# A change to a kernel

A Trainium2 kernel in raw Bass. Each change is traced through the code before it is run; then its result is given, and at the end why.

## The kernel

This version passes the check below. Parts that the changes do not touch are left out, as marked.

~~~python
from contextlib import ExitStack
import concourse.bass as bass
from concourse import mybir
F32 = mybir.dt.float32
F32R = mybir.dt.float32r
BF16 = mybir.dt.bfloat16
I32 = mybir.dt.int32
U32 = mybir.dt.uint32
ET = mybir.EngineType
ALU = mybir.AluOpType
ACT = mybir.ActivationFunctionType
AX = mybir.AxisListType
P = 128
BANK = 512
TAPS = 4
TOP_K = 2
LN_EPS = 1e-5
RMS_EPS = 1.1920929e-07
# ... lines 19 to 21 left out
class Queue:
    def __init__(self, name, counts):
        self.name, self.steps, self.seen, self.counts = name, [], {}, counts
    def put(self, make, after=(), signal=None, by=1):
        waits = []
        for done in after:
            if done is not None and self.seen.get(done[0], 0) < done[1]:
                self.seen[done[0]] = done[1]
                waits.append(done)
        token = None
        if signal is not None:
            self.counts[signal] = self.counts.get(signal, 0) + by
            token = (signal, self.counts[signal])
        self.steps.append((waits, make, signal, by))
        return token
    def play(self, engine, semaphores):
        for waits, make, signal, by in self.steps:
# ... lines 39 to 41 left out
            if signal is not None:
                made.then_inc(semaphores[signal], by)
class Ring:
    def __init__(self, buffers):
        self.buffers, self.free, self.at = buffers, [()] * len(buffers), -1
    def take(self):
        self.at = (self.at + 1) % len(self.buffers)
        return self.at, self.buffers[self.at], self.free[self.at]
def mamba_moe(nc, xT_d, x_d, w_in_d, conv_w_d, conv_b_d, norm_w_d, w_out_d, dt_bias_d, a_log_d,
              d_skip_d, router_d, rms_w_d, w1_d, w2_d, out_d):
    D = xT_d.shape[0]
    TOK = xT_d.shape[1]
    NB = 8
    NC = TOK // P
    CPB = NC // NB
    NT = NC // 4
    TPB = NT // NB
    NH = dt_bias_d.shape[1]
    DI = norm_w_d.shape[1] * P
    HD = DI // NH
    NBLK = conv_b_d.shape[1]
    NE = w1_d.shape[1] // (2 * P)
    NR = router_d.shape[1]
    HB = 2
    W = 4 * P
    REGION = TOK + P
# ... lines 68 to 73 left out
    with ExitStack() as ctx:
        def sb(name, shape, dt=F32):
            return ctx.enter_context(nc.sbuf_tensor(name, shape, dt))
# ... lines 77 to 79 left out
        conv_w = sb("conv_w", [P, NBLK, TAPS])
        conv_b = sb("conv_b", [P, NBLK])
# ... lines 82 to 85 left out
        d_skip = sb("d_skip", [P, NH])
# ... lines 87 to 90 left out
        ident = sb("ident", [P, P])
        upto = sb("upto", [P, P])
# ... lines 93 to 99 left out
        expert_no_i = sb("expert_no_i", [P, NR], I32)
        first_row = sb("first_row", [P, NR])
        a_rate = sb("a_rate", [P, NH])
        dt = sb("dt", [P, NC, NH])
        a_log_step = sb("a_log_step", [P, NC, NH])
        a_hi = sb("a_hi", [P, NC, NH], F32R)
        a_lo = sb("a_lo", [P, NC, NH], F32R)
# ... lines 107 to 124 stand in the diff
        xend = [sb(f"xend{i}", [P, DI]) for i in range(2)]
        xskip = sb("xskip", [P, DI])
        state = [sb(f"state{i}", [P, DI]) for i in range(2)]
        state_kept = sb("state_kept", [P, DI])
        y_carried = sb("y_carried", [P, DI])
        y_inside = sb("y_inside", [P, DI])
        g = [sb(f"g{i}", [P, DI]) for i in range(3)]
        squares = Ring([sb(f"squares{i}", [P, DI], BF16) for i in range(2)])
        g_ss = sb("g_ss", [P, NC])
        g_rs = sb("g_rs", [P, NC])
        gT = [sb(f"gT{i}", [P, DI // P, P]) for i in range(2)]
        bn = sb("bn", [P, NC, 6])
        mv = sb("mv", [P, NC, 2])
        rstd = sb("rstd", [P, NC])
        x_ss = sb("x_ss", [P, NC])
        x_ms = sb("x_ms", [P, NC])
        x_rs = sb("x_rs", [P, NC])
        x_rq = sb("x_rq", [P, NC])
        ROW = D + 1
        rows = [sb(f"rows{i}", [P, TOP_K, 4, ROW]) for i in range(2)]
# ... lines 145 to 162 left out
        banks = [ctx.enter_context(nc.psum_tensor(f"bank{i}", [P, BANK], F32)) for i in range(8)]
        act_banks, dve_banks = Ring(banks[0:3]), Ring(banks[3:6])
        proj_bank, down_bank = banks[6], banks[7]
        bank_free = {"proj": (), "down": ()}
        GROUPS = SLOT_TILES // 4
        spare = xT[:]
        def carve(n):
            nonlocal spare
            got, spare = spare[:, 0:n], spare[:, n:]
            return got
        slots_in = [carve(4 * ROW).rearrange("p (n d) -> p n d", n=4) for _ in range(5)]
# ... lines 174 to 179 stand in the diff
        def load(q, dst, src, signal):
            return q.put(lambda e: e.dma_start(dst, src), signal=signal, by=16)
        w1_v = w1_d.rearrange("p (e f) -> p e f", e=NE)
        w2_v = w2_d.rearrange("p (e k f) -> p e k f", e=NE, k=HB)
        xT_in = [None] * NB
        x_in = [None] * NB
        w_in_in = load(sp, w_in[:], w_in_d, "w_in_loaded")
        span = CPB * P
# ... lines 188 to 203 left out
        def const(make, after=()):
# ... lines 205 to 208 left out
        for buf in xdt:
            const(lambda e, buf=buf: e.memset(buf[:, DI:], 0.0))
        for buf in chosen:
            const(lambda e, buf=buf: e.memset(buf[:, 4, :], 0.0))
        const(lambda e: e.affine_select(out=upto[:], in_=ones[:], compare_op=ALU.is_ge, fill=0.0, base=0,
                                        pattern=[[1, P]], channel_multiplier=-1), [m1])
# ... lines 215 to 225 left out
        consts = const(lambda e: e.tensor_copy(first_row[:], expert_no_i[:]), [iota_done])
        c1 = dve.put(lambda e: e.tensor_copy(ones_b[:], ones[:]), [consts], "consts_cast")
        c2 = dve.put(lambda e: e.tensor_copy(beyond_r[:], beyond[:]), [consts], "consts_cast")
# ... lines 229 to 237 left out
        def steps_of(c0, c1):
            n = c1 - c0
            bias = dt_bias[:].unsqueeze(1).to_broadcast([P, 4, NH])
            for q0 in range(c0, c1, 4):
                i, bank, free = dve_banks.take()
                for c in range(q0, q0 + 4):
                    made = pe.put(lambda e, c=c, bank=bank: e.matmul(bank[:, c % 4 * P:(c % 4 + 1) * P], xT[:, c * P:(c + 1) * P],
# ... lines 245 to 249 left out
            cut = slice(c0, c1)
# ... lines 251 to 265 left out
            d = dve.put(lambda e: e.tensor_tensor(al, t, rates, ALU.mult), [d, rate], "dt")
            d = dve.put(lambda e: e.tensor_scalar(al, al, A_FLOOR, None, ALU.max), [d], "dt")
            d = dve.put(lambda e: e.tensor_copy(a_hi[:, cut, :], al), [d], "dt")
            d = dve.put(lambda e: e.tensor_tensor(a_lo[:, cut, :], al, a_hi[:, cut, :].bitcast(F32), ALU.subtract), [d], "dt")
            for lhs, dst in ((upto, into), (beyond, outof), (ones, whole)):
                i, bank, free = act_banks.take()
                s_ps = bank[:, 0:n * NH]
                m = pe.put(lambda e, lhs=lhs, s_ps=s_ps: e.matmul(s_ps, lhs[:], a_log_step[:, cut, :].rearrange("p c h -> p (c h)"), start=True, stop=True),
                           [d, consts, *free], "chunk_sums")
# ... lines 275 to 293 stand in the diff
            return a
        raw_free = {}
# ... lines 296 to 302 stand in the diff
            if t % TPB == 0:
                halo = pool.put(lambda e: e.memset(r[:, 0:TAPS - 1], 0.0), free_r, "halo")
            else:
                halo = pool.put(lambda e: e.tensor_copy(r[:, 0:TAPS - 1], tail[:, k, :]), [*free_r, tail_done[k]], "halo")
            i, bank, free = act_banks.take()
# ... lines 308 to 323 stand in the diff
            s = c % len(zs)
            m = pe.put(lambda e: e.matmul(bank[:, 0:DI], xT[:, c * P:(c + 1) * P], w_in[:, 0:DI], start=True, stop=True),
                       [xT_in[c // CPB], w_in_in, *free], "z")
            a = act.put(lambda e: e.activation(zs[s][:], bank[:, 0:DI], ACT.Silu), [m, zs_free[s]], "z_silu")
            act_banks.free[i] = (a,)
            return a
        free_xb, free_gram, free_mix, free_xdt, free_xend, free_xskip, free_y = ([()] * 2 for _ in range(7))
        state_done = {}
        state_read = {}
        g_free = [()] * len(g)
        heads = lambda ap: ap.rearrange("p (h e) -> p h e", h=NH)
        per_head = lambda s: s.unsqueeze(2).to_broadcast([P, NH, HD])
        def sum_squares(dst, src, after):
            i, buf, free = squares.take()
# ... lines 338 to 488 stand in the diff
                m = pe.put(lambda e, k=k: e.transpose(bank[:, k * P:(k + 1) * P], rows[t % 2][:, 0, k, 0:D], ident[:]), [xn_done[t], *free], "xnT")
            a = act.put(lambda e: e.activation(xnT[t % 3][:], bank[:], ACT.Copy), [m, *xnT_free[t % 3]], "xnT_copied")
            act_banks.free[i] = (a,)
            rows_free[t % 2] = (m,)
            expert_in[t] = a
        def route(t):
            c0, cut = 4 * t, slice(4 * t, 4 * t + 4)
# ... lines 496 to 504 stand in the diff
                d = dve.put(lambda e, c=c: e.max_index(top_i[:, c, :], top_v[:, c0 + c, :], logits[:, c0 + c, :]), [d, row_seen[0]], "top")
            d = dve.put(lambda e: e.tensor_copy(top_f[:], top_i[:, :, 0:TOP_K]), [d], "top")
            for k in range(TOP_K):
                d = dve.put(lambda e, k=k: e.tensor_tensor(hot[:, k], expert_no[:].unsqueeze(1).to_broadcast([P, 4, NR]), top_f[:, :, k:k + 1].to_broadcast([P, 4, NR]), ALU.is_equal), [d, consts], "hot")
            ch = chosen[t % 2]
            logits_done[t] = dve.put(lambda e: e.tensor_tensor(ch[:, 0:4, :], hot[:, 0], hot[:, 1], ALU.add), [d, ranked[0]], "hot")
        row_seen = [None]
# ... lines 512 to 524 stand in the diff
            dve_banks.free[i] = (dn,)
            next_done[0] = dn
            for k in range(TOP_K):
                d2 = dve.put(lambda e, k=k: e.tensor_tensor(row_hot[:, k], hot[:, k], row_of[:], ALU.mult), [d, row_seen[0]], "rows")
            d = dve.put(lambda e: e.tensor_reduce(row_f[:], row_hot[:].rearrange("p k c r -> p (k c) r"), AX.X, ALU.add), [d2], "rows")
            d = dve.put(lambda e: e.tensor_copy(row_u[t % 2][:], row_f[:]), [d, *row_u_free[t % 2]], "rows")
            row_seen[0] = d
            for k in range(TOP_K):
                for c in range(4):
                    s = pool.put(lambda e, k=k, c=c: e.indirect_dma_start(dispatched, bass.IndirectOffsetOnAxis(ap=row_u[t % 2][:, 4 * k + c:4 * k + c + 1], axis=0), rows[t % 2][:, k, c, :], None),
                                 [d, *last_scatter[t]], f"dispatched{t % 2}", 16)
            rows_free[t % 2] = (*rows_free[t % 2], s)
            row_u_free[t % 2] = (s,)
            last_scatter[t] = s
# ... lines 539 to 541 left out
        def scale_w1(w1, nos, loaded):
            for n, k in enumerate(nos):
                made = dve.put(lambda e, n=n, k=k: e.tensor_scalar(w1[:, n], w1[:, n], rms_w[:, k:k + 1], None, ALU.mult), [loaded, rms_w_in], "w1_scaled")
# ... lines 545 to 556 left out
        def shared_down(t, c):
            n = (NE - NR) * HB
            for u in range(n):
                e_no, k = divmod(u, HB)
                m = pe.put(lambda e, u=u, e_no=e_no, k=k: e.matmul(down_bank[:, c * P:(c + 1) * P], hid[(4 * t + u) % len(hid)][:, c * P:(c + 1) * P], w2_shared[:, e_no, k, :], start=(u == 0), stop=(u == n - 1)),
                           [hid_done[t], w2_in, *bank_free["down"]], "down")
            if c == 3:
                for u in range(n):
                    hid_free[(4 * t + u) % len(hid)] = (m,)
                acc_done[t] = dve.put(lambda e: e.tensor_tensor(x[:, 4 * t:4 * t + 4, :], down_bank[:].rearrange("p (c d) -> p c d", c=4), x[:, 4 * t:4 * t + 4, :], ALU.add), [m, *last_xn[t]], "shared_added")
                bank_free["down"] = (acc_done[t],)
        def gate_weights():
            best = top_v[:, :, 0:1]
            d = dve.put(lambda e: e.tensor_tensor(gexp[:], logits[:], best.to_broadcast([P, NC, NR]), ALU.subtract), [logits_done[NT - 1]], "gate")
            d = dve.put(lambda e: e.tensor_tensor(pick_v[:], top_v[:, :, 0:TOP_K], best.to_broadcast([P, NC, TOP_K]), ALU.subtract), [], "gate")
            a = act.put(lambda e: e.activation(gexp[:], gexp[:], ACT.Exp), [d], "gate_exp")
            a = act.put(lambda e: e.activation(pick_v[:], pick_v[:], ACT.Exp), [], "gate_exp")
            d = dve.put(lambda e: e.tensor_reduce(gsum[:], gexp[:], AX.X, ALU.add), [a], "gate")
            d = dve.put(lambda e: e.reciprocal(gsum[:], gsum[:]), [d], "gate")
            d = dve.put(lambda e: e.tensor_tensor(pick_v[:], pick_v[:], gsum[:].unsqueeze(2).to_broadcast([P, NC, TOP_K]), ALU.mult), [d], "gate")
            d = dve.put(lambda e: e.tensor_reduce(gden[:], pick_v[:], AX.X, ALU.add), [d], "gate")
            d = dve.put(lambda e: e.tensor_scalar(gden[:], gden[:], GATE_EPS, None, ALU.add), [d], "gate")
# ... lines 579 to 599 stand in the diff
            now = next_row[NT % 2]
            d0 = dve.put(lambda e: e.tensor_tensor(fill_row[:], now[:], first_row[:], ALU.add), [next_done[0]], "table")
            for n in range(NR):
                filled = pool.put(lambda e, n=n: e.indirect_dma_start(dispatched, bass.IndirectOffsetOnAxis(ap=fill_row[:, n:n + 1], axis=0), filler[:], None), [d0], "filled", 16)
            d = dve.put(lambda e: e.scalar_tensor_tensor(end_row[:], expert_no[:], -float(REGION), now[:], ALU.mult, ALU.add), [d0], "table")
            d = dve.put(lambda e: e.tensor_scalar(count_i[:], end_row[:], float(P - 1), None, ALU.add), [d], "table")
            d = dve.put(lambda e: e.tensor_scalar(count_i[:], count_i[:], P.bit_length() - 1, None, ALU.arith_shift_right), [d], "table")
            d = dve.put(lambda e: e.tensor_copy(tiles_of[:], count_i[:]), [d], "table")
            d = dve.put(lambda e: e.tensor_tensor(lower[:], expert_no[:].unsqueeze(1).to_broadcast([P, NR, NR]), expert_no[:].unsqueeze(2).to_broadcast([P, NR, NR]), ALU.is_lt), [d], "table")
# ... lines 609 to 629 left out
        def load_regs(q, engine, name, table, n, after):
            def make(e):
                hi = NR - 1 if name == "expert" else NR * REGION
                _, vals = nc.values_load_multi_w_load_instructions(table[n // 8:n // 8 + 1, 0:8], engines=(engine,), min_val=0, max_val=hi, skip_runtime_bounds_check_because="worked out from counts")
# ... lines 634 to 678 left out
        def routed_down(gr, tab):
# ... lines 680 to 682 left out
            for n in range(4 * gr, 4 * gr + 4):
                n2, j = n // 2, n % 4
                hb = n2 % len(hidden_r)
                for k in range(HB):
                    at = (n % 2 * HB + k) * P
# ... lines 688 to 701 left out
        def gather(t, done):
            b = t % len(picked)
            for k in range(TOP_K):
                src = returned[k * TOK + t * W:k * TOK + (t + 1) * W, :].rearrange("(c p) d -> p c d", p=P)
                s = sp.put(lambda e, k=k, src=src: e.dma_start(picked[b][:, k], src), [*done, *picked_free[b]], f"picked{b}", 16)
            picked_done[t] = s
        def finish(t, gate):
            b = t % len(picked)
            for k in range(TOP_K):
                for c in range(4 * t, 4 * t + 4):
# ... lines 712 to 776 stand in the diff
        for gr in range(4):
            fetch(gr, tab)
        turn_slots(0)
        for n in range(4):
            pick_w1(n, tab)
# ... lines 782 to 789 left out
                routed_hidden(2 * gr + 2)
                routed_hidden(2 * gr + 3)
            tails[gr % len(slots_out)] = routed_down(gr, tab)
            if gr + 4 < GROUPS:
                fetch(gr + 4, tab)
# ... lines 795 to 808 stand in the diff
        @block.sync
        def _(e):
            sp.play(e, semaphores)
        @block.scalar
        def _(e):
            act.play(e, semaphores)
        @block.vector
        def _(e):
            dve.play(e, semaphores)
        @block.gpsimd
        def _(e):
            pool.play(e, semaphores)
        @block.tensor
        def _(e):
            pe.play(e, semaphores)
def kernel(**inputs):
# ... lines 825 to 834 left out
    def rows(v):
# ... lines 836 to 861 left out
    got = r.results[0]["out_dram"]
    return np.ascontiguousarray(got.transpose(1, 0, 2)).reshape(nb, length, d)
~~~

## The check

Each version is built for the chip and then run in the instruction-level simulator with its race detector on. The run must end, and the outputs must be finite and agree with the reference within bounds. A version can fail by a data race, a semaphore race, a deadlock, NaN or inf, wrong values, a read of memory that it has not written, or a refusal by the build. The simulator fills memory that was never written with NaN and refuses most reads of bytes that still belong to an earlier tile.

## Change 1, to the kernel above

~~~diff
--- before.py
+++ after.py
@@ -107,18 +107,17 @@
         into = sb("into", [P, NC, NH])
         outof = sb("outof", [P, NC, NH])
         whole = sb("whole", [P, NC, NH])
-        arow = [[sb(f"arow{i}_{n}", [P, NH, P], F32R) for n in ("hi", "lo")] for i in range(2)]
-        decay_area = sb("decay_area", [P, CPB + 3, NH, P])
-        decay = [decay_area[:, i] for i in range(CPB + 3)]
+        arow = [[sb(f"arow{i}_{n}", [P, NH, P], F32R) for n in ("hi", "lo")] for i in range(4)]
+        decay_area = sb("decay_area", [P, 7, NH, P])
+        decay = [decay_area[:, i] for i in range(7)]
         w1_routed = decay_area[:].rearrange("p n h i -> p (n h i)")[:, 0:NR * HB * P].rearrange("p (e f) -> p e f", e=NR)
-        gexp = decay_area[:].rearrange("p n h i -> p (n h i)")[:, NR * HB * P:NR * HB * P + NC * NR].rearrange("p (c r) -> p c r", c=NC)
         raw = [sb(f"raw{i}", [P, TAPS - 1 + W]) for i in range(3)]
         tail = sb("tail", [P, NBLK, TAPS - 1])
         xbcT_area = sb("xbcT_area", [P, 2, NBLK, W])
         xbcT = [xbcT_area[:, i] for i in range(2)]
         w2_routed = xbcT_area[:].rearrange("p n k i -> p (n k i)")[:, 0:NR * HB * D].rearrange("p (e f) -> p e f", e=NR)
         zs = [sb(f"zs{i}", [P, DI]) for i in range(4)]
-        xb = [sb(f"xb{i}", [P, DI + P]) for i in range(2)]
+        xb = [sb(f"xb{i}", [P, DI + P]) for i in range(4)]
         gram = [sb(f"gram{i}", [P, P]) for i in range(2)]
         mix = [sb(f"mix{i}", [P, NH, P]) for i in range(2)]
         xdt = [sb(f"xdt{i}", [P, DI + HD]) for i in range(2)]
@@ -174,6 +173,7 @@
         slotsT = [carve(W) for _ in range(2)]
         w1_now = [carve(HB * P) for _ in range(4)]
         slots_out = [carve(W) for _ in range(3)]
+        gexp = carve(NC * NR).rearrange("p (c r) -> p c r", c=NC)
         hidden_r = [hid[i][:] for i in range(4)]
         spare = xT[:]
         picked = [carve(TOP_K * W).rearrange("p (k c d) -> p k c d", k=TOP_K, c=4) for n in range(4)]
@@ -275,19 +275,21 @@
                 a = act.put(lambda e, dst=dst, s_ps=s_ps: e.activation(dst[:, cut, :].rearrange("p c h -> p (c h)"), s_ps, ACT.Exp), [m], "chunk_decays")
                 act_banks.free[i] = (a,)
             return d, a
-        arow_free = [None, None]
+        arow_free = [None] * len(arow)
         decay_free = [None] * len(decay)
-        def decays_of(c, steps):
-            bufs, slot = arow[c % 2], c % len(decay)
-            for buf, part in zip(bufs, (a_hi, a_lo)):
-                one = pool.put(lambda e, buf=buf, part=part: e.tensor_tensor(buf[:], upto[:].unsqueeze(1).to_broadcast([P, NH, P]),
-                                                                             part[:, c, :].bitcast(F32).unsqueeze(2).to_broadcast([P, NH, P]), ALU.mult),
-                               [steps[0], consts, arow_free[c % 2]], "arow")
+        arow_done = {}
+        def arows_of(c, steps):
+            for buf, part in zip(arow[c % len(arow)], (a_hi, a_lo)):
+                arow_done[c] = pool.put(lambda e, buf=buf, part=part: e.tensor_tensor(buf[:], upto[:].unsqueeze(1).to_broadcast([P, NH, P]),
+                                                                                      part[:, c, :].bitcast(F32).unsqueeze(2).to_broadcast([P, NH, P]), ALU.mult),
+                                        [steps[0], consts, arow_free[c % len(arow)]], "arow")
+        def decays_of(c):
+            slot = c % len(decay)
             i, bank, free = act_banks.take()
-            for n, buf in enumerate(bufs):
+            for n, buf in enumerate(arow[c % len(arow)]):
                 m = pe.put(lambda e, n=n, buf=buf: e.matmul(bank[:], beyond_r[:], buf[:].rearrange("p h i -> p (h i)"), start=(n == 0), stop=(n == 1)),
-                           [one, c2, *free], "segment_sums")
-            arow_free[c % 2] = m
+                           [arow_done[c], c2, *free], "segment_sums")
+            arow_free[c % len(arow)] = m
             a = act.put(lambda e: e.activation(decay[slot].rearrange("p h i -> p (h i)"), bank[:], ACT.Exp),
                         [m, decay_free[slot]], "decays")
             act_banks.free[i] = (a,)
@@ -296,7 +298,8 @@
         tail_done = {}
         xbc_done = {}
         xbc_read = {}
-        def conv_of(u):
+        conv_in, conv_sum = {}, {}
+        def conv_project(u):
             t, k = divmod(u, NBLK)
             b, r, o = t // TPB, raw[u % len(raw)], xbcT[t % 2]
             free_r = raw_free.get(u - len(raw), ())
@@ -308,16 +311,24 @@
             m = pe.put(lambda e: e.matmul(bank[:], w_in[:, DI + k * P:DI + (k + 1) * P], xT[:, t * W:(t + 1) * W], start=True, stop=True),
                        [xT_in[b], w_in_in, *free], "xbc")
             a = act.put(lambda e: e.activation(r[:, TAPS - 1:], bank[:], ACT.Copy), [m, *free_r], "xbc_raw")
+            a2 = act.put(lambda e: e.activation(o[:, k, :], bank[:], ACT.Identity, scale=conv_w[:, k, 0:1], bias=conv_b[:, k:k + 1]),
+                         [conv_w_in, conv_b_in, xbc_read.get((t - 2, k))], "xbc_raw")
+            act_banks.free[i] = (a2,)
+            conv_in[u] = (a, a2, halo)
+        def conv_taps(u):
+            t, k = divmod(u, NBLK)
+            r, o = raw[u % len(raw)], xbcT[t % 2]
+            a, d, halo = conv_in[u]
             tail_done[k] = pool.put(lambda e: e.tensor_copy(tail[:, k, :], r[:, W:W + TAPS - 1]), [a, halo], "tail")
-            a = act.put(lambda e: e.activation(o[:, k, :], bank[:], ACT.Identity, scale=conv_w[:, k, 0:1], bias=conv_b[:, k:k + 1]),
-                        [conv_w_in, conv_b_in, xbc_read.get((t - 2, k))], "xbc_raw")
-            act_banks.free[i] = (a,)
-            d = a
             for n in range(TAPS - 1):
                 d = dve.put(lambda e, n=n: e.scalar_tensor_tensor(o[:, k, :], r[:, n:n + W], conv_w[:, k, TAPS - 1 - n:TAPS - n], o[:, k, :], ALU.mult, ALU.add),
                             [d, halo], "conv")
             raw_free[u] = (d, tail_done[k])
-            xbc_done[t, k] = act.put(lambda e: e.activation(o[:, k, :], o[:, k, :], ACT.Silu), [d], "xbc_silu")
+            conv_sum[u] = d
+        def conv_silu(u):
+            t, k = divmod(u, NBLK)
+            o = xbcT[t % 2]
+            xbc_done[t, k] = act.put(lambda e: e.activation(o[:, k, :], o[:, k, :], ACT.Silu), [conv_sum[u]], "xbc_silu")
         zs_free = [None] * len(zs)
         def z_of(c):
             i, bank, free = act_banks.take()
@@ -338,151 +349,168 @@
             a = act.put(lambda e: e.activation(buf[:, 0:src.shape[1]], src, ACT.Square, accum_out=dst), [after, *free], "squares")
             squares.free[i] = (a,)
             return a
-        def scan_turn(c):
-            t, at, h = c // 4, (c % 4) * P, c % 2
-            o = xbcT[t % 2]
+        chunk = {}
+        def turn_xb(c):
+            t, at = c // 4, (c % 4) * P
+            o, buf = xbcT[t % 2], xb[c % len(xb)]
             i, bank, free = act_banks.take()
             for k in range(3):
                 m = pe.put(lambda e, k=k: e.transpose(bank[:, k * P:(k + 1) * P], o[:, k, at:at + P], ident[:]), [xbc_done[t, k], consts, *free], "token_major")
-            a = act.put(lambda e: e.activation(xb[h][:], bank[:, 0:3 * P], ACT.Copy), [m, *free_xb[h]], "xb")
+            a = act.put(lambda e: e.activation(buf[:], bank[:, 0:3 * P], ACT.Copy), [m, *chunk.get(c - len(xb), {}).get("xb_free", ())], "xb")
             act_banks.free[i] = (a,)
-            xv = heads(xb[h][:, 0:DI])
-            p1 = dve.put(lambda e: e.tensor_tensor(heads(xdt[h][:, 0:DI]), xv, per_head(dt[:, c, :]), ALU.mult), [a, consts, *free_xdt[h]], "xdt")
-            p2 = dve.put(lambda e: e.tensor_tensor(heads(xend[h][:]), heads(xdt[h][:, 0:DI]), per_head(outof[:, c, :]), ALU.mult), [p1, *free_xend[h]], "xend")
-            free_xb[h] = (p1,)
             if c % 4 == 3:
                 for k in range(2):
                     xbc_read[t, k] = m
-            return dict(xdt=p1, xend=p2, xb=a)
-        def scan_pe(c, made):
+            chunk[c] = dict(xb=a)
+        def gram_and_state_add(c, cs):
             i, bank, free = dve_banks.take()
-            gram_at = slice(DI, DI + P)
-            after = None
             if c < NC:
-                t, at, h = c // 4, (c % 4) * P, c % 2
+                t, at = c // 4, (c % 4) * P
                 o = xbcT[t % 2]
-                mg = pe.put(lambda e: e.matmul(bank[:, gram_at], o[:, 2, at:at + P], o[:, 3, at:at + P], start=True, stop=True), [xbc_done[t, 2], xbc_done[t, 3], *free], "gram")
+                m = pe.put(lambda e: e.matmul(bank[:, DI:DI + P], o[:, 2, at:at + P], o[:, 3, at:at + P], start=True, stop=True), [xbc_done[t, 2], xbc_done[t, 3], *free], "gram")
                 if c % 4 == 3:
-                    xbc_read[t, 2] = mg
-                dgm = dve.put(lambda e: e.tensor_tensor(gram[h][:], bank[:, gram_at], upto[:], ALU.mult), [mg, *free_gram[h], consts], "gram_masked") if c == 0 else None
-            if c == 0:
-                dve_banks.free[i] = (dgm,)
+                    xbc_read[t, 2] = m
+                chunk[c]["gram"] = (bank, m, i)
+            if cs >= 0:
+                h, buf = cs % 2, xb[cs % len(xb)]
+                m = pe.put(lambda e: e.matmul(bank[:, 0:DI], buf[:, DI:DI + P], xend[h][:], start=True, stop=True), [chunk[cs]["xend"], chunk[cs]["xb"], *free], "state_add")
+                free_xend[h] = (m,)
+                if c < NC:
+                    chunk[c]["gram"] = (bank, m, i)
+                chunk[cs]["xb_free"] = (*chunk[cs].get("xb_free", ()), m)
+                chunk[cs]["add"] = (bank, m, i)
+        def outputs(c):
+            t, at, h = c // 4, (c % 4) * P, c % 2
+            o = xbcT[t % 2]
+            i, bank, free = dve_banks.take()
+            for k in range(NH):
+                m = pe.put(lambda e, k=k: e.matmul(bank[:, k * HD:k * HD + P], mix[h][:, k, :], xdt[h][:, k * HD:k * HD + P], start=True, stop=True),
+                           [chunk[c]["mix"], chunk[c]["xdt"], *free], "y_inside")
+            free_mix[h] = (m,)
+            free_xdt[h] = (m, chunk[c]["xend"])
+            if c % CPB:
+                m = pe.put(lambda e: e.matmul(bank[:, DI:2 * DI], o[:, 3, at:at + P], state[(c - 1) % 2][:], start=True, stop=True), [state_done[c - 1]], "y_carried")
+                state_read[c - 1] = (*state_read.get(c - 1, ()), m)
+            if c % 4 == 3:
+                xbc_read[t, 3] = m
+            chunk[c]["out"] = (bank, m, i)
+        def masked_gram(c):
+            bank, m, i = chunk[c]["gram"]
+            d = dve.put(lambda e: e.tensor_tensor(gram[c % 2][:], bank[:, DI:DI + P], upto[:], ALU.mult), [m, *free_gram[c % 2], consts], "gram_masked")
+            chunk[c]["gram_masked"] = d
+            dve_banks.free[i] = (d,)
+        def next_state(c):
+            bank, m, i = chunk[c]["add"]
+            before = state_read.get(c - 2, ())
+            if c % CPB == 0:
+                d = dve.put(lambda e: e.tensor_copy(state[c % 2][:], bank[:, 0:DI]), [m, *before], "state")
             else:
-                p, ph = made[c - 1], (c - 1) % 2
-                mu = pe.put(lambda e: e.matmul(bank[:, 0:DI], xb[ph][:, DI:DI + P], xend[ph][:], start=True, stop=True), [p["xend"], p["xb"], *free], "state_add")
-                free_xend[ph] = (mu,)
-                free_xb[ph] = (*free_xb[ph], mu)
-                first = (c - 1) % CPB == 0
-                before = state_read.get(c - 3, ())
-                if first:
-                    ds = dve.put(lambda e: e.tensor_copy(state[(c - 1) % 2][:], bank[:, 0:DI]), [mu, *before], "state")
-                else:
-                    pk = pool.put(lambda e: e.tensor_tensor(heads(state_kept[:]), heads(state[c % 2][:]), per_head(whole[:, c - 1, :]), ALU.mult), [state_done[c - 2]], "state_kept")
-                    ds = dve.put(lambda e: e.tensor_tensor(state[(c - 1) % 2][:], bank[:, 0:DI], state_kept[:], ALU.add), [mu, pk, *before], "state")
-                    state_read[c - 2] = (*state_read.get(c - 2, ()), pk)
-                state_done[c - 1] = ds
-                if c < NC:
-                    dgm = dve.put(lambda e: e.tensor_tensor(gram[h][:], bank[:, gram_at], upto[:], ALU.mult), [mg, *free_gram[h]], "gram_masked")
-                    dve_banks.free[i] = (ds, dgm)
-                else:
-                    dve_banks.free[i] = (ds,)
-            if c < NC:
-                slot = c % len(decay)
-                dm = dve.put(lambda e: e.tensor_tensor(mix[h][:], decay[slot], gram[h][:].unsqueeze(1).to_broadcast([P, NH, P]), ALU.mult),
-                             [dec[c], dgm, *free_mix[h]], "mix")
-                decay_free[slot] = dm
-                free_gram[h] = (dm,)
-                made[c]["mix"] = dm
-        def scan_out(c, made, z):
-            p, t, at, h = made[c], c // 4, (c % 4) * P, c % 2
-            o = xbcT[t % 2]
-            first = c % CPB == 0
-            iy, ybank, yfree = dve_banks.take()
-            for k in range(NH):
-                my = pe.put(lambda e, k=k: e.matmul(ybank[:, k * HD:k * HD + P], mix[h][:, k, :], xdt[h][:, k * HD:k * HD + P], start=True, stop=True),
-                            [p["mix"], p["xdt"], *yfree], "y_inside")
-            if not first:
-                my = pe.put(lambda e: e.matmul(ybank[:, DI:2 * DI], o[:, 3, at:at + P], state[(c - 1) % 2][:], start=True, stop=True), [state_done[c - 1]], "y_carried")
-                state_read[c - 1] = (my,)
-            if c % 4 == 3:
-                xbc_read[t, 3] = my
-            free_mix[h] = (my,)
-            free_xdt[h] = (my, p["xend"])
-            y = y_inside if first else y_carried
-            px = dve.put(lambda e: e.tensor_tensor(heads(xskip[:]), heads(xb[h][:, 0:DI]), per_head(d_skip[:]), ALU.mult), [d_skip_in, p["xb"], *free_xskip[0]], "xskip")
-            free_xb[h] = (*free_xb[h], px)
-            if not first:
-                dve.put(lambda e: e.tensor_tensor(heads(y_carried[:]), heads(ybank[:, DI:2 * DI]), per_head(into[:, c, :]), ALU.mult), [my, *free_y[0]], "y")
-            dy = dve.put(lambda e: e.tensor_tensor(y_inside[:], ybank[:, 0:DI], xskip[:], ALU.add), [my, px, *free_y[0]], "y")
-            dve_banks.free[iy] = (dy,)
-            free_xskip[0] = (dy,)
-            if not first:
-                dy = dve.put(lambda e: e.tensor_tensor(y_carried[:], y_carried[:], y_inside[:], ALU.add), [dy], "y")
+                d = dve.put(lambda e: e.tensor_tensor(state[c % 2][:], bank[:, 0:DI], state_kept[:], ALU.add), [m, kept[c], *before], "state")
+            state_done[c] = d
+            dve_banks.free[i] = (d,)
+        kept = {}
+        def keep_state(c):
+            if c % CPB:
+                kept[c] = pool.put(lambda e: e.tensor_tensor(heads(state_kept[:]), heads(state[(c - 1) % 2][:]), per_head(whole[:, c, :]), ALU.mult), [state_done[c - 1], head[1], rest[1]], "state_kept")
+                state_read[c - 1] = (*state_read.get(c - 1, ()), kept[c])
+        def scale_x(c):
+            h, xv = c % 2, heads(xb[c % len(xb)][:, 0:DI])
+            d = dve.put(lambda e: e.tensor_tensor(heads(xdt[h][:, 0:DI]), xv, per_head(dt[:, c, :]), ALU.mult), [chunk[c]["xb"], consts, *free_xdt[h]], "xdt")
+            chunk[c]["xdt"] = d
+            chunk[c]["xend"] = dve.put(lambda e: e.tensor_tensor(heads(xend[h][:]), heads(xdt[h][:, 0:DI]), per_head(outof[:, c, :]), ALU.mult), [d, head[1], rest[1], *free_xend[h]], "xend")
+            chunk[c]["xb_free"] = (d,)
+        def mixing(c):
+            slot, h = c % len(decay), c % 2
+            d = dve.put(lambda e: e.tensor_tensor(mix[h][:], decay[slot], gram[h][:].unsqueeze(1).to_broadcast([P, NH, P]), ALU.mult),
+                        [dec[c], chunk[c]["gram_masked"], *free_mix[h]], "mix")
+            decay_free[slot] = d
+            free_gram[h] = (d,)
+            chunk[c]["mix"] = d
+        def gate_y(c):
+            bank, m, i = chunk[c]["out"]
+            px = dve.put(lambda e: e.tensor_tensor(heads(xskip[:]), heads(xb[c % len(xb)][:, 0:DI]), per_head(d_skip[:]), ALU.mult), [d_skip_in, chunk[c]["xb"]], "xskip")
+            chunk[c]["xb_free"] = (*chunk[c]["xb_free"], px)
+            if c % CPB:
+                dve.put(lambda e: e.tensor_tensor(heads(y_carried[:]), heads(bank[:, DI:2 * DI]), per_head(into[:, c, :]), ALU.mult), [m], "y")
+            d = dve.put(lambda e: e.tensor_tensor(y_inside[:], bank[:, 0:DI], xskip[:], ALU.add), [m, px], "y")
+            dve_banks.free[i] = (d,)
+            if c % CPB:
+                d = dve.put(lambda e: e.tensor_tensor(y_inside[:], y_carried[:], y_inside[:], ALU.add), [d], "y")
             gi, zi = c % len(g), c % len(zs)
-            dg = dve.put(lambda e: e.tensor_tensor(g[gi][:], y[:], zs[zi][:], ALU.mult), [dy, z, *g_free[gi]], "gated")
-            zs_free[zi] = dg
-            free_y[0] = (dg,)
-            a = sum_squares(g_ss[:, c:c + 1], g[gi][:], dg)
-            return dg, a
+            d = dve.put(lambda e: e.tensor_tensor(g[gi][:], y_inside[:], zs[zi][:], ALU.mult), [d, zt[c], *g_free[gi]], "gated")
+            zs_free[zi] = d
+            gated[c] = d
         gT_free = [None, None]
         gT_done = {}
         def pow_of(dst, src, mul, add, after, signal, keep=None):
             base = dst if keep is None else keep
             one = pool.put(lambda e: e.tensor_scalar(base, src, mul, add, ALU.mult, ALU.add), after, signal)
             return pool.put(lambda e: e.tensor_tensor(dst, base, neg_half[:, 0:src.shape[1]], ALU.pow), [one], signal)
-        def turn_g(c, gated):
+        def turn_g(c):
             gi = c % len(g)
+            chunk[c]["g_ss"] = sum_squares(g_ss[:, c:c + 1], g[gi][:], gated[c])
             i, bank, free = act_banks.take()
             for k in range(DI // P):
-                m = pe.put(lambda e, k=k: e.transpose(bank[:, k * P:(k + 1) * P], g[gi][:, k * P:(k + 1) * P], ident[:]), [gated[c][0], *free], "gT")
-            g_free[gi] = (m, gated[c][1])
+                m = pe.put(lambda e, k=k: e.transpose(bank[:, k * P:(k + 1) * P], g[gi][:, k * P:(k + 1) * P], ident[:]), [gated[c], *free], "gT")
+            g_free[gi] = (m, chunk[c]["g_ss"])
             a = act.put(lambda e: e.activation(gT[c % 2][:].rearrange("p k i -> p (k i)"), bank[:, 0:DI], ACT.Copy), [m, gT_free[c % 2]], "gT_copied")
             act_banks.free[i] = (a,)
             gT_done[c] = a
-        def project(c, gated):
+        def project(c):
             j = c % 4
             for k in range(DI // P):
                 m = pe.put(lambda e, k=k: e.matmul(proj_bank[:, j * D:(j + 1) * D], gT[c % 2][:, k, :], w_out[:, k, :], start=(k == 0), stop=(k == DI // P - 1)),
                            [gT_done[c], w_out_ready, *bank_free["proj"]], "out_proj")
             gT_free[c % 2] = m
-            if j < 3:
-                return None
-            c0 = c - 3
-            rs = pow_of(g_rs[:, c0:c0 + 4], g_ss[:, c0:c0 + 4], 1.0 / DI, LN_EPS, [gated[c][1]], "g_rs")
+            if j == 3:
+                projected[c // 4] = m
+                g_rs_done[c // 4] = pow_of(g_rs[:, c - 3:c + 1], g_ss[:, c - 3:c + 1], 1.0 / DI, LN_EPS, [chunk[c]["g_ss"]], "g_rs")
+        projected, g_rs_done, stats = {}, {}, {}
+        def residual(t):
+            c0, m, rs = 4 * t, projected[t], g_rs_done[t]
             for n in range(4):
-                d = dve.put(lambda e, n=n: e.scalar_tensor_tensor(x[:, c0 + n, :], proj_bank[:, n * D:(n + 1) * D], g_rs[:, c0 + n:c0 + n + 1], x[:, c0 + n, :], ALU.mult, ALU.add), [m, rs, x_in[c // CPB]], "residual")
+                d = dve.put(lambda e, n=n: e.scalar_tensor_tensor(x[:, c0 + n, :], proj_bank[:, n * D:(n + 1) * D], g_rs[:, c0 + n:c0 + n + 1], x[:, c0 + n, :], ALU.mult, ALU.add), [m, rs, x_in[c0 // CPB]], "residual")
             bank_free["proj"] = (d,)
-            return ln_stats(c // 4, d)
+            stats[t] = ln_stats(t, d)
         def ln_stats(t, after):
             for c in range(4 * t, 4 * t + 4):
                 d = dve.put(lambda e, c=c: e.bn_stats(bn[:, c, :], x[:, c, :]), [after], "ln_stats")
             for c in range(4 * t, 4 * t + 4):
                 d = dve.put(lambda e, c=c: e.bn_aggr(mv[:, c, :], bn[:, c, :]), [d], "ln_stats")
             return d
-        def normalise(t, stats, signal):
+        rstd_done = {}
+        def ln_factor(t):
             c0 = 4 * t
-            r = pow_of(rstd[:, c0:c0 + 4], mv[:, c0:c0 + 4, 1], 1.0, LN_EPS, [stats], signal + "_rstd")
+            rstd_done[t] = pow_of(rstd[:, c0:c0 + 4], mv[:, c0:c0 + 4, 1], 1.0, LN_EPS, [stats[t]], "rstd")
+        def normalise(t, signal):
+            c0, r = 4 * t, rstd_done[t]
             for c in range(c0, c0 + 4):
-                d = dve.put(lambda e, c=c: e.tensor_scalar(x[:, c, :], x[:, c, :], mv[:, c, 0:1], rstd[:, c:c + 1], ALU.subtract, ALU.mult), [r, stats], signal)
+                d = dve.put(lambda e, c=c: e.tensor_scalar(x[:, c, :], x[:, c, :], mv[:, c, 0:1], rstd[:, c:c + 1], ALU.subtract, ALU.mult), [r, stats[t]], signal)
             return d
         rows_free = [(), ()]
         xn_done, rq_done, expert_in, logits_done, last_scatter = {}, {}, {}, {}, {}
         xnT_free = [()] * len(xnT)
-        def feed(t, stats):
-            c0, cut = 4 * t, slice(4 * t, 4 * t + 4)
-            d = normalise(t, stats, "x1")
+        def center(t):
+            c0 = 4 * t
+            d = normalise(t, "x1")
             for c in range(c0, c0 + 4):
                 a = sum_squares(x_ss[:, c:c + 1], x[:, c, :], d)
-            rs = pow_of(x_rs[:, cut], x_ss[:, cut], 1.0 / D, RMS_EPS, [a], "x_rs", keep=x_ms[:, cut])
+            x_squared[t] = a
+        x_squared, x_rs_done, targets = {}, {}, {}
+        def rms_factor(t):
+            cut, buf = slice(4 * t, 4 * t + 4), rows[t % 2]
+            x_rs_done[t] = pow_of(x_rs[:, cut], x_ss[:, cut], 1.0 / D, RMS_EPS, [x_squared[t]], "x_rs", keep=x_ms[:, cut])
+            targets[t] = pool.put(lambda e: e.iota(buf[:, :, :, D:ROW].bitcast(I32).rearrange("p k c o -> p k (c o)"), pattern=[[TOK, TOP_K], [P, 4]], base=4 * t * P, channel_multiplier=1), rows_free[t % 2], "row_targets")
+        def feed(t):
+            c0, cut, buf, rs = 4 * t, slice(4 * t, 4 * t + 4), rows[t % 2], x_rs_done[t]
             rq_done[t] = dve.put(lambda e: e.tensor_tensor(x_rq[:, cut], x_ms[:, cut], x_rs[:, cut], ALU.mult), [rs], "x_rq")
-            buf = rows[t % 2]
-            target = pool.put(lambda e: e.iota(buf[:, :, :, D:ROW].bitcast(I32).rearrange("p k c o -> p k (c o)"), pattern=[[TOK, TOP_K], [P, 4]], base=c0 * P, channel_multiplier=1), rows_free[t % 2], "row_targets")
             for k in range(TOP_K):
                 for c in range(c0, c0 + 4):
                     a = act.put(lambda e, k=k, c=c: e.activation(buf[:, k, c - c0, 0:D], x[:, c, :], ACT.Copy, scale=x_rs[:, c:c + 1]), [rs, *rows_free[t % 2]], "xn")
                 if k == 0:
                     xn_done[t] = a
-            last_scatter[t] = [a, target]
+            last_scatter[t] = [a, targets[t]]
+            last_xn[t] = [a]
         def turn_x(t):
             i, bank, free = act_banks.take()
             for k in range(4):
@@ -496,9 +524,14 @@
             i, bank, free = dve_banks.take()
             for k in range(4):
                 m = pe.put(lambda e, k=k: e.matmul(bank[:, k * P:(k + 1) * P], xnT[t % 3][:, k * P:(k + 1) * P], router[:], start=True, stop=True), [expert_in[t], router_in, consts, *free], "router")
+            xnT_free[t % 3] = (m,)
+            routing[t] = (i, bank, m)
+        routing, ranking = {}, {}
+        def choose(t):
+            c0, cut = 4 * t, slice(4 * t, 4 * t + 4)
+            i, bank, m = routing[t]
             dl = dve.put(lambda e: e.tensor_tensor(logits[:, cut, :], bank[:].rearrange("p (c r) -> p c r", c=4)[:, :, 0:NR], x_rq[:, cut].unsqueeze(2).to_broadcast([P, 4, NR]), ALU.mult), [m, rq_done[t]], "logits")
             dve_banks.free[i] = (dl,)
-            xnT_free[t % 3] = (m,)
             for c in range(4):
                 d = dve.put(lambda e, c=c: e.max(top_v[:, c0 + c, :], logits[:, c0 + c, :]), [dl], "top")
             for c in range(4):
@@ -512,13 +545,17 @@
         ranked = [None]
         next_done = [next_row_at]
         row_u_free = [(), ()]
-        def dispatch(t):
+        def rank(t):
             i, bank, free = dve_banks.take()
             ch, n5 = chosen[t % 2], 5 * NR
             pe.put(lambda e: e.matmul(bank[:, 0:n5], before_b[:], ch[:].rearrange("p c r -> p (c r)"), start=True, stop=False, skip_group_check=True), [logits_done[t], c1, *free], "rank")
             for c in range(4):
                 m = pe.put(lambda e, c=c: e.matmul(bank[:, (c + 1) * NR:n5].rearrange("p (n r) -> p n r", r=NR), ones_b[:], ch[:, c:c + 1, :].to_broadcast([P, 4 - c, NR]), start=False, stop=(c == 3), skip_group_check=True), [], "rank")
             ranked[0] = m
+            ranking[t] = (i, bank, m)
+        def dispatch(t):
+            i, bank, m = ranking[t]
+            n5 = 5 * NR
             now, then = next_row[t % 2], next_row[(t + 1) % 2]
             d = dve.put(lambda e: e.tensor_tensor(row_of[:], bank[:, 0:4 * NR].rearrange("p (c r) -> p c r", r=NR), now[:].unsqueeze(1).to_broadcast([P, 4, NR]), ALU.add), [m, next_done[0], row_seen[0]], "rows")
             dn = dve.put(lambda e: e.tensor_tensor(then[:], bank[:, 4 * NR:n5], now[:], ALU.add), [m, row_seen[0]], "rows")
@@ -579,21 +616,19 @@
             d = dve.put(lambda e: e.reciprocal(gden[:], gden[:]), [d], "gate")
             return dve.put(lambda e: e.tensor_tensor(pick_v[:], pick_v[:], gden[:].unsqueeze(2).to_broadcast([P, NC, TOP_K]), ALU.mult), [d], "gate")
         TP = SLOT_TILES // 8
-        end_row = sb("end_row", [P, NR])
+        spare = mix[0][:].rearrange("p h i -> p (h i)")
+        lower = carve(NR * NR).rearrange("p (a b) -> p a b", a=NR)
+        is_past = carve(8 * NR)[0:TP, :].rearrange("p (n r) -> p n r", r=NR)
+        is_in = carve(8 * NR)[0:TP, :].rearrange("p (n r) -> p n r", r=NR)
+        end_row, tiles_of, tile_base, tile_end, row_base_all = (carve(NR) for _ in range(5))
+        row_base = row_base_all[0:TP, :]
         fill_row = sb("fill_row", [P, NR], U32)
         count_i = sb("count_i", [P, NR], I32)
-        tiles_of = sb("tiles_of", [P, NR])
-        lower = sb("lower", [P, NR, NR])
-        tile_base = sb("tile_base", [P, NR])
-        tile_end = sb("tile_end", [P, NR])
         tile_no = sb("tile_no", [TP, 8])
         tile_no_i = sb("tile_no_i", [TP, 8], I32)
-        is_past = sb("is_past", [TP, 8, NR])
-        is_in = sb("is_in", [TP, 8, NR])
         in_any = sb("in_any", [TP, 8])
         t_expert = sb("t_expert", [TP, 8])
         t_row = sb("t_row", [TP, 8])
-        row_base = sb("row_base", [TP, NR])
         expert_reg = sb("expert_reg", [TP, 8], I32)
         row_reg = sb("row_reg", [TP, 8], I32)
         def tables():
@@ -712,65 +747,91 @@
                     d = dve.put(lambda e, c=c, k=k: e.scalar_tensor_tensor(x[:, c, :], picked[b][:, k, c % 4, :], pick_v[:, c, k:k + 1], x[:, c, :], ALU.mult, ALU.add),
                                 [picked_done[t], gate, acc_done[t], d if k else None], "routed_added")
             picked_free[b] = (d,)
-            d = ln_stats(t, d)
-            return d
-        def store(t, d):
-            d = normalise(t, d, "x2")
+            stats[t] = ln_stats(t, d)
+            ln_factor(t)
+        def store(t):
+            d = normalise(t, "x2")
             return sp.put(lambda e: e.dma_start(out_d[:, 4 * t:4 * t + 4, :], x[:, 4 * t:4 * t + 4, :]), [d], "stored", 16)
         tile_no_done = pool.put(lambda e: e.iota(tile_no_i[:], pattern=[[1, 8]], base=0, channel_multiplier=8), [], "consts")
         tile_no_done = pool.put(lambda e: e.tensor_copy(tile_no[:], tile_no_i[:]), [tile_no_done], "consts")
         head = steps_of(0, CPB)
-        dec = {c: decays_of(c, head) for c in range(CPB)}
+        dec, zt, gated = {}, {}, {}
+        for c in range(4):
+            arows_of(c, head)
+            dec[c] = decays_of(c)
         rest = steps_of(CPB, NC)
         w1s_ready = scale_w1(w1_shared, range(NR, NE), w1_in)
         w1r_ready, w2r_in, last_xn = [None], [None], {}
-        for u in range(5):
-            conv_of(u)
-        zt, made, gated, stats = {0: z_of(0)}, {}, {}, {}
-        for i in range(NC + 22):
-            if i < NC:
-                made[i] = scan_turn(i)
-            if i <= NC:
-                scan_pe(i, made)
-            if i < NC and i + 5 < NT * NBLK:
-                conv_of(i + 5)
-            if i + 1 < NC:
+        AHEAD = 5
+        def at(i, lo, n):
+            return 0 <= i - lo < n
+        for i in range(-AHEAD, NC + 32):
+            c, t, k = i, i // 4, i % 4
+            if 0 <= i + AHEAD - 2 < NT * NBLK:
+                conv_silu(i + AHEAD - 2)
+            if 0 <= i + 1 < NC:
                 zt[i + 1] = z_of(i + 1)
-            if 1 <= i <= NC:
-                gated[i - 1] = scan_out(i - 1, made, zt[i - 1])
-            if 3 <= i < NC + 3:
-                turn_g(i - 3, gated)
-            if 4 <= i < NC + 4:
-                got = project(i - 4, gated)
-                if got is not None:
-                    stats[(i - 4) // 4] = got
-            j, k = i - 8, i % 4
-            t = j // 4
-            if k == 0 and 0 <= t < NT:
-                feed(t, stats[t])
-                last_xn[t] = list(last_scatter[t])
-            if k == 1 and 0 <= t < NT:
-                turn_x(t)
-            if k == 2 and 0 <= t < NT:
-                route(t)
-            if k == 3 and 0 <= t < NT:
-                dispatch(t)
+            if at(i, 0, NC):
+                turn_xb(i)
+            if 0 <= i + AHEAD < NT * NBLK:
+                conv_project(i + AHEAD)
+            u = i - 18
+            if 0 <= u < NC:
+                shared_down(u // 4, u % 4)
             u = i - 14
-            if 0 <= u < 4 * NT:
-                shared_down(u // 4, u % 4)
-            u = i - 10
-            if 0 <= u < 4 * NT:
+            if 0 <= u < NC:
                 shared_hidden(u // 4, u % 4)
-            if i % CPB == CPB - 2 and i + 2 < NC:
-                b = i // CPB + 1
-                for n in range(b * CPB, (b + 1) * CPB):
-                    dec[n] = decays_of(n, rest)
-            if i == NC + 1:
+            if at(i, 4, NC):
+                turn_g(i - 4)
+            if at(i, 5, NC):
+                project(i - 5)
+            if i % 4 == 2 and 4 <= i + 2 < NC:
+                for n in range(i + 2, i + 6):
+                    dec[n] = decays_of(n)
+            if k == 0 and at(t, 3, NT):
+                turn_x(t - 3)
+            if k == 1 and at(t, 3, NT):
+                route(t - 3)
+            if k == 3 and at(t, 3, NT):
+                rank(t - 3)
+            if at(i, 3, NC):
+                keep_state(i - 3)
+            if 4 <= i + 6 < NC:
+                arows_of(i + 6, head if i + 6 < CPB else rest)
+            if k == 3 and at(t, 2, NT):
+                rms_factor(t - 2)
+            if k == 1 and at(t, 2, NT):
+                ln_factor(t - 2)
+            if at(i, 1, NC):
+                masked_gram(i - 1)
+            if k == 2 and at(t, 3, NT):
+                choose(t - 3)
+            if k == 0 and at(t, 4, NT):
+                dispatch(t - 4)
+            if at(i, 3, NC):
+                next_state(i - 3)
+                gate_y(i - 3)
+            if at(i, 0, NC + 2):
+                gram_and_state_add(i, i - 2)
+            if at(i, 1, NC):
+                mixing(i - 1)
+                scale_x(i - 1)
+            if at(i, 2, NC):
+                outputs(i - 2)
+            if 0 <= i + AHEAD - 1 < NT * NBLK:
+                conv_taps(i + AHEAD - 1)
+            if k == 0 and at(t, 2, NT):
+                residual(t - 2) if (t - 2) in projected else None
+            if k == 2 and at(t, 2, NT):
+                center(t - 2)
+            if k == 3 and at(t, 2, NT):
+                feed(t - 2)
+            if i == NC + 3:
                 w2r_in[0] = sp.put(lambda e: e.dma_start(w2_routed, w2_d[:, 0:NR * HB * D].rearrange("p (e f) -> p e f", e=NR)), [xbc_read[t, n] for n in range(NBLK) for t in (NT - 2, NT - 1)], "w2r_loaded", 16)
                 w1r_in = sp.put(lambda e: e.dma_start(w1_routed, w1_v[:, 0:NR]), decay_free, "w1r_loaded", 16)
-            if i == NC + 7:
+            if i == NC + 12:
                 w1r_ready[0] = scale_w1(w1_routed, range(NR), w1r_in)
-            if i == 4 * (NT - 1) + 11:
+            if i == 4 * (NT + 3):
                 tab = tables()
                 slots_ready = (last_scatter[NT - 1], last_scatter[NT - 2], tab[0], filler_region)
         gate = gate_weights()
@@ -795,14 +856,13 @@
         done = list(tails.values())
         for t in range(3):
             gather(t, done)
-        got = {}
         for t in range(NT + 1):
             if t + 3 < NT:
                 gather(t + 3, done)
             if t < NT:
-                got[t] = finish(t, gate)
+                finish(t, gate)
             if t:
-                last = store(t - 1, got[t - 1])
+                last = store(t - 1)
         sp.put(lambda e: e.nop(), [last])
         semaphores = {n: ctx.enter_context(nc.semaphore(n)) for n in counts}
         block = ctx.enter_context(nc.Block())
~~~

### Trace

1. Hunks in order.
- `arow` goes from 2 to 4 pairs. `decay_area` goes from `CPB + 3` to 7 slots. `gexp` moves from `decay_area` to a carve of `xT`. `xb` goes from 2 to 4. `zs` stays at 4, as a context line.
- `decays_of` splits into `arows_of` and `decays_of`. The conv splits into `conv_project`, `conv_taps` and `conv_silu`.
- `scan_turn`, `scan_pe` and `scan_out` become `turn_xb`, `gram_and_state_add`, `outputs`, `masked_gram`, `next_state`, `keep_state`, `scale_x`, `mixing` and `gate_y`. The waits `free_xskip` and `free_y` go.
- `turn_g`, `project`, `residual`, `ln_factor`, `center`, `rms_factor` and `feed` are resplit. `route` splits off `choose`, and `dispatch` splits off `rank`.
- Table scratch moves into `mix[0]`. `finish` and `store` pass through `stats` and `rstd_done`.
- The main loop runs from -5 to NC + 31 in a new order.

2. Shapes. `bank[:, DI:2*DI]` and `arow` used as `p (h i)` against one bank fit DI = 256, NH = 4, HD = 64, D = 128, ROW = 129, and NR is 14. Carves before `gexp` take 5*516 + 2*512 + 4*256 + 3*512 = 6164 columns. The older carve already needed that much, so TOK is at least 8192 if it is a power of two, and NC = 64. `gexp` adds 896, giving 7060. `w1_routed` needs 3584 of 7*512 = 3584. The `mix[0]` carve takes 196 + 112 + 112 + 70 = 490 of 512. All of these fit. SBUF changes by +8192 - 8192 + 3072, less about 1960 bytes; the total cannot be formed because declarations are left out.

3. Can the schedule deadlock? `put` accepts only tokens already made, so every printed wait points backwards in one emission order that each queue follows. No cycle can form. The danger is the opposite one: a `*_free` entry read in Python before the call that should fill it, so that an old token is used. Each ring is therefore checked by iteration number.

4. `arow` (4): `arows_of(c)` runs at i = c-6. `arows_of(8)` at i = 2 follows `decays_of(4..7)` in that same iteration, so `arow_free[0]` is fresh. `decay` (7): at i = 2, `decays_of(7)` uses slot 0, and `mixing(0)` ran at i = 1. At i = 6, n = 11 uses slot 4 and `mixing(4)` ran at i = 5. The distance is exact and holds.

5. Conv: project at u-5, taps at u-4, silu at u-3. `raw_free[u-3]` is set at i = u-7. For `xbc_read[t-2, 0]`, `turn_xb(4t-5)` runs at i = 4t-5 ahead of `conv_project(4t)` in that iteration. Block 3 is set by `outputs(4t-5)` at i = 4t-3 and needed at 4t-2. Silu for u = 4t+3 comes at i = 4t, before the gram. These orders close.

6. `xb` (4): `turn_xb(c)` at i = c reads `xb_free` of c-4, filled by `scale_x` at c-3, the state add at c-2 and `gate_y` at c-1. All three are present. `mix`, `xdt` and `xend` (2 each): chunk c is written at i = c+1 and its predecessor freed at i = c. `state`: `next_state(c)` at c+3 reads `state_read[c-2]`, filled by `outputs(c-1)` at c+1 and `keep_state(c-1)` at c+2. Held.

7. DVE banks (3). Steady takes over four iterations are G0, O0, R1, G1, O1, G2, O2, K3, G3, O3. O1 follows O0, freed by `gate_y` in iteration 1. G2 follows R1, freed by `choose` in iteration 2. G4 follows K3, freed by `dispatch` in iteration 4. O2 follows G1, freed by `next_state` in iteration 2. `next_state` overwrites the `gram_masked` token with its own, later on the same engine; the Trainium skill's PSUM page calls the VectorE queue strict FIFO. `masked_gram` also waits for the state-add matmul sharing its bank, through `chunk[c]["gram"] = (bank, m, i)`.

8. Now `zs`, four buffers. The writer is `act.put(... e.activation(zs[s][:], bank[:, 0:DI], ACT.Silu), [m, zs_free[s]], "z_silu")`. The reader is `dve.put(... tensor_tensor(g[gi][:], y_inside[:], zs[zi][:], ALU.mult), [d, zt[c], ...])`, followed by `zs_free[zi] = d`. The loop emits `zt[i + 1] = z_of(i + 1)` near its top and `gate_y(i - 3)` much later. Chunks i+1 and i-3 differ by 4, so both use one buffer.
- i = -1, 0, 1, 2 write z(0), z(1), z(2), z(3) into zs[0], zs[1], zs[2], zs[3].
- i = 3: `z_of(4)` takes s = 0 with `zs_free[0]` still None, so only `m` is awaited. `gate_y(0)` is then emitted and reads zs[0].
- i = 7: `z_of(8)` uses `zs_free[0]` from `gate_y(0)`, while `gate_y(4)`, reading zs[0], comes afterwards.
- i = NC-2: `z_of(NC-1)` races in the same way with `gate_y(NC-5)`.

9. Is the pair at i = 3 ordered by anything else? The Silu comes first in emission, so no ACT or PE wait before it can name `gate_y(0)`. For the reverse order, DVE work before the gating is `masked_gram(2)`, `next_state(0)`, `xskip` on `xb` of chunk 0, and the y add on the PE token of iteration 2. `zt[0]` is an older `z_silu` count. None names the count of z(4). The write and read are therefore unordered both ways. The old loop ran `z_of(i + 1)` against `scan_out(i - 1)`, two apart in four buffers, so its recorded token was recent enough.

10. Remaining places. `g` (3): `gate_y(c)` at c+3 and `turn_g(c-3)` at c+1, safe. `gT`: `turn_g(c)` at c+4 and `project(c-2)` at c+3, safe. `proj_bank`: `residual` in iteration 4t+8, next `project` in 4t+9. `rows`: `rms_factor` at 4t+11 after `dispatch(t-2)` at 4t+8. `hot`: `dispatch(t-1)` at 4t+12, `choose(t)` at 4t+14. The dropped `free_xskip` is covered because the following DVE add or gating waits for the instruction that read `xskip`. For `y_inside`, the new write waits for `px`, which follows the old gating in the FIFO. The left-out body of `shared_hidden` cannot be checked; its distance to `shared_down` is still 4.

11. Weighing. The `zs` pair is unordered on every schedule, first at chunk 4 against chunk 0. Wrong gated values are possible from it, but depend on timing, so the race is the earlier finding. The forecast is a data race on `zs0` between the ScalarE Silu and the VectorE gating multiply.

Verdict before the run: it fails with a data race (chance of passing: 4 in 100).

### Result

The version failed with a data race.

~~~text
RaceCondition: Single-core race (core 0)
READ(zs0) without proper synchronization with prior op WRITE(zs0) which is Activation instruction #57, but this READ is only synchronized with Activation instructions through #52.
Prior Instruction I-1362 : ACT Activation wait:S[z]>=5 out=[dt.float32@zs0_set:[[256, 128], [1, 256]]] in=[dt.float32@bank2_set:[[512, 128], [1, 256]], 0, 1, 0] func=ActivationFunctionType.Silu  update:S[z_silu]++1
Current Instruction I-3612 : DVE TensorTensor wait:S[z_silu]>=1 out=[dt.float32@g0_set:[[256, 128], [1, 256]]] in=[dt.float32@y_inside_set:[[256, 128], [1, 256]], dt.float32@zs0_set:[[256, 128], [1, 256]]] op=AluOpType.mult  update:S[gated]++1
~~~

## Trying a fix

Step 8 found it: Activation #57 is the Silu of chunk 4 into `zs0`, put at i = 3 before `gate_y(0)`, the `wait:S[z_silu]>=1` reader. A repair must emit each `z_of` after the gating four chunks back; `z_of(i)` does so without another buffer.

~~~diff
--- before.py
+++ after.py
@@ -770,6 +770,6 @@
             if 0 <= i + AHEAD - 2 < NT * NBLK:
                 conv_silu(i + AHEAD - 2)
-            if 0 <= i + 1 < NC:
-                zt[i + 1] = z_of(i + 1)
+            if 0 <= i < NC:
+                zt[i] = z_of(i)
             if at(i, 0, NC):
                 turn_xb(i)
~~~

`z_of(c)` now comes at i = c, and `gate_y(c - 4)` at i = c - 1, so `zs_free` holds the right token; `gate_y(c)` at c + 3 still finds `zt[c]`. No memory is added, and every wait still names an earlier token, so no deadlock arises. The other printed rings close by iteration number. What remains is a fault hidden in left-out lines, chiefly `shared_hidden` or the routed part. Chance of passing: 86 in 100.

The patched version passed the check.

The pass confirms that the patched lines close the race, in the simulator and not on a chip, and shows no second fault behind it. The patch cures the fault: each Silu that reuses a `zs` buffer now waits for the gating that read it. It gives up one iteration of lead, as `z_of(c)` comes three iterations before `gate_y(c)` instead of four. `zs` keeps four buffers, and the rest of the change stands. The "must" of the try holds only for four buffers: with five, `z_of(i + 1)` would reuse the buffer of chunk i-4, whose `gate_y(i - 4)` was put one iteration earlier.

## Why change 1 failed

The deciding rule comes from the code: `put` can wait only for a token already recorded, so `zs_free[zi] = d` has to run before the `z_of` that reuses the buffer. Before the change, the gating that freed a buffer ran two iterations before its next write.

A chip could be harmed too (not run). The Trainium skill's architecture page says engines run in parallel and synchronize only through semaphores, so z(4) may replace z(0) before it is read.

The trace in hindsight. The forecast was right. Step 8 decided it by pairing the write with the read, and step 9 showed that no other wait orders them. One inference in step 2 is a guess: "NC = 64" does not follow from TOK being "at least 8192", and the input shapes are not printed. Step 10 left `shared_hidden` open because its body is left out. The patched version leaves the schedules of steps 4 to 7 unchanged, so its pass, in the simulator, supports them. The trace named no second fault, and the run showed none.

To carry over. When a software-pipelined loop is reordered around buffers whose free tokens are looked up at emission, compare the writer-to-reader chunk distance with the buffer count. If the distance is smaller and each reader records the token of its own chunk, the token is already recorded. If they are equal, the reader that records the token must be emitted before the writer in the iteration, unless another wait orders the two. If the distance is larger, the order within the iteration does not help, and the distance or the buffer count has to change.
